# A change to a kernel

A Trainium2 kernel in raw Bass. Each change is traced through the code before it is run; then its result is given, and at the end why.

## The inputs

From the reference program:

~~~python
kernel_name = 'mk_perceiver_d1_seqx_r4_9545d5'
~~~

The reference program's inputs, by name, type and shape:

~~~text
x: float32 [2, 256, 256]
ctx_512: float32 [2, 4096, 128]
L0_xattn_Wq: float32 [256, 256]
L0_xattn_bq: float32 [256]
L0_xattn_Wk: float32 [128, 256]
L0_xattn_bk: float32 [256]
L0_xattn_Wv: float32 [128, 256]
L0_xattn_bv: float32 [256]
L0_xattn_Wo: float32 [256, 256]
L0_xattn_bo: float32 [256]
L0_attn_Wqkv_w: float32 [768, 256]
L0_attn_Wqkv_b: float32 [768]
L0_attn_proj: float32 [24, 16]
L0_attn_out_w: float32 [256, 256]
L0_attn_out_b: float32 [256]
L0_ffn_qw: float32 [256, 256]
L0_ffn_qb: float32 [256]
L0_ffn_kw: float32 [256, 64]
L0_ffn_kb: float32 [64]
L0_ffn_vw: float32 [256, 64]
L0_ffn_vb: float32 [64]
L0_ffn_ow: float32 [256, 256]
L0_ffn_ob: float32 [256]
L0_ffn_gate_w: float32 [256, 8]
L0_ffn_w1: float32 [8, 256, 512]
L0_ffn_w2: float32 [8, 512, 256]
L0_ffn_norm1_w: float32 [256]
L0_ffn_norm2_w: float32 [256]
~~~

## The kernel

This version passes the check below. Parts that the changes do not touch are left out, as marked.

~~~python
from contextlib import ExitStack
import concourse.bass as bass
from concourse import mybir
F32 = mybir.dt.float32
F32R = mybir.dt.float32r
BF16 = mybir.dt.bfloat16
F16 = mybir.dt.float16
ALU = mybir.AluOpType
ACT = mybir.ActivationFunctionType
AX = mybir.AxisListType
P = 128
B, L, D = 2, 256, 256
H, DH = 16, 16
NK, DC = 4096, 128
RT = B * L // P
KT = D // P
GH = 4
NG = B * H // GH
M = 24
E, FF, CAP = 8, 512, 160
TPB = NK // P
VW = DH + 1
# ... lines 23 to 66 left out
def build(nc, t_in, out):
    with ExitStack() as ctx:
        place = {}
        free = [-(-nc.sbuf_base // 64) * 64]
        def sb(name, shape, dt=F32, over=None, off=0):
            n = 2 if dt in (BF16, F16) else 4
            for x in shape[1:]:
                n *= x
            if over is None:
                at = free[0]
                free[0] += -(-n // 32) * 32
            else:
                at = place[over] + off
            place[name] = at
            return nc.alloc_sbuf_tensor_at(name, shape, dt, offset=at)
        def sem(name):
            return ctx.enter_context(nc.semaphore(name))
        ps = ctx.enter_context(nc.psum_tensor("ps", [P, 8, 512], F32))
        identf = sb("identf", [P, P])
        identb = sb("identb", [P, P], BF16)
        onesf = sb("onesf", [P, P])
        X = sb("X", [P, RT, D])
        lnx = sb("lnx", [P, RT, D])
        lnT = sb("lnT", [P, KT, B * L])
# ... lines 91 to 102 left out
        big = sb("big", [P, 2, GH, NK], BF16)
# ... lines 104 to 110 left out
        Vg = sb("Vg", [P, 2, TPB * GH * VW + 32 - VW])
# ... lines 112 to 172 left out
        def link_dve(ins):
            count["dve"] += 1
            ins.then_inc(s_dve_own, 1)
            nc.vector.wait_ge(s_dve_own, count["dve"])
# ... lines 177 to 180 left out
        def link_pool(ins):
            count["pool"] += 1
            ins.then_inc(s_pool_own, 1)
            nc.gpsimd.wait_ge(s_pool_own, count["pool"])
        xin = t_in["x"].rearrange("b (r p) d -> p (b r) d", p=P)
        cin = t_in["ctx_512"].rearrange("b (p t) c -> p b t c", p=P)
        def view(tensor_words, at, shape, dt=F32):
            n = 1
            for x in shape[1:]:
                n *= x
            words = n if dt == F32 else n // 2
            v = tensor_words[:, at:at + words]
            if dt != F32:
                v = v.bitcast(dt)
            if len(shape) == 2:
                return v
            names = "abcd"[:len(shape) - 1]
            return v.rearrange(f"p ({' '.join(names)}) -> p {' '.join(names)}",
                               **{c: x for c, x in zip(names, shape[1:])})
        bigw = big.rearrange("p a j n -> p (a j n)").bitcast(F32)
        ctxw = ctxT.rearrange("p b n -> p (b n)")
        kw_ = kpt.rearrange("p a n -> p (a n)")
        vgw = Vg.rearrange("p g n -> p (g n)")
        ptw = PT.rearrange("p a n -> p (a n)")
        QN = view(bigw, 0, [P, RT, H, P], BF16)
        KN = view(bigw, 4096, [P, RT, H, P], BF16)
        FQ = view(bigw, 8192, [P, RT, H, P], BF16)
        FK = view(bigw, 12288, [P, RT, H, P], BF16)
        wqkvT = view(ctxw, 512, [P, KT, 3 * D])
        projb = view(ctxw, 0, [P, 8 * M])
        w1 = view(ctxw, 0, [P, E, KT, FF])
        w2 = view(bigw, 8192, [P, E, FF // P, D])
        QK = view(kw_, 0, [P, RT, 2 * D])
        fq = view(kw_, 2048, [P, RT, H, M])
        fk = view(kw_, 3584, [P, RT, H, M])
        FKL = view(kw_, 5120, [P, RT, H, M], BF16)
        PG = view(kw_, 0, [P, 2, GH * L])
        As = view(kw_, 2048, [P, RT, H, VW])
        Gs = view(kw_, 3136, [P, RT, H, VW])
        xT = view(vgw, 0, [P, 2, KT, B * L])
        xsq = view(vgw, 2048, [P, RT, 2 * D])
        KSg = view(vgw, 0, [P, 2, 2 * GH * P], BF16)
# ... lines 223 to 229 stand in the diff
        woT2 = view(ptw, 2048, [P, KT, D])
        OTg = view(ptw, 2560, [P, L])
        wn1 = view(ptw, 1024, [P, D])
        wn2 = view(ptw, 1280, [P, D])
        gate = view(ptw, 1536, [P, KT, E])
        lowb = view(ptw, 1600, [P, 2, P], BF16)
        maskq = view(krw, 0, [P, 2, L], F16)
        maskk = view(krw, 256, [P, 2, L], F16)
        wmask = view(krw, 512, [P, 2, L])
        small = Qg.rearrange("p a r n -> p (a r n)")
        identh = sb("identh", [P, P], F16)
        biases = sb("biases", [P, 6 * D + 128])
        s_w2_in = sem("s_w2_in")
        s_proj_in = sem("s_proj_in")
        s_w3_in = sem("s_w3_in")
        s_experts_in = sem("s_experts_in")
        s_wT = sem("s_wT")
# ... lines 247 to 283 left out
        def slot_rows(j, n):
            return slice(64 * (j // 2) + DH * n, 64 * (j // 2) + DH * n + DH)
        def load_slots(sp, g, half):
# ... lines 287 to 289 left out
            elif g == 1 and half == 0:
                sp.wait_ge(s_spare_read, READ_NO["C", 7] + 1)
            ks = slice(2048 * half, 2048 * half + 2048)
            for j in range(GH):
                r = 64 * (g % 2) + DH * j
                for n, part in enumerate(KSL):
                    sp.dma_start(stack[slot_rows(j, n), g % 2, j % 2, ks].bitcast(F32),
                                 kparts[part][r:r + DH, ks]).then_inc(s_slots[g % 2][half], 16)
        def wait_loaded(eng, g, half):
            eng.wait_ge(s_slots[g % 2][half], SPI * (g // 2 + 1))
        def group_rows(pool, g):
# ... lines 301 to 304 left out
            for q in range(2):
# ... lines 306 to 311 left out
                ins = pool.tensor_tensor(slot(1), src, slot(0), ALU.subtract)
# ... lines 313 to 318 left out
        with nc.Block() as block:
            @block.sync
            def _(sp):
# ... lines 322 to 324 left out
                sp.dma_start(X[:, :, :], xin).then_inc(s_x_in, 16)
# ... lines 326 to 334 left out
                for t in range(2):
                    rows = stack[64 * t + SR:64 * t + MR, 0, :, :].bitcast(F32).rearrange("p j (c n) -> p (j c) n", n=512)
                    sp.dma_start(rows[:, 1:16, :],
                                 rows[:, 0:1, :].broadcast_to([MR - SR, 15, 512])).then_inc(s_ones_even, 16)
                for part, made in (("h", s_k_high), ("l", s_k_parts)):
                    sp.wait_ge(made, 4)
                    for j in range(GH):
                        for n in range(len(KSL)):
                            if KSL[n] == part:
                                sp.dma_start(stack[slot_rows(j, n), 0, j % 2, 0:2048].bitcast(F32),
                                             kparts[part][DH * j:DH * j + DH, 0:2048]).then_inc(s_slots[0][0], 16)
            @block.gpsimd
            def _(pool):
                pool.memset(onesf[:, :], 1.0).then_inc(s_const, 1)
                link_pool(pool.memset(identf[:, :], 0.0))
                link_pool(pool.affine_select(out=identf[:, :], in_=identf[:, :], compare_op=ALU.not_equal, fill=1.0,
                                             base=0, pattern=[[-1, P]], channel_multiplier=1))
                pool.tensor_copy(identb[:, :], identf[:, :]).then_inc(s_const, 1)
# ... lines 353 to 356 left out
            def _(act):
# ... lines 358 to 364 left out
                for k in range(KT):
                    act.wait_ge(s_rowsT, k + 1)
                    act.activation(lnT[:, k, :], LB[k], ACT.Copy).then_inc(s_rowsT_read, 1)
                act.wait_ge(s_wk_in, 32)
                for c in range(NCT + 1):
# ... lines 370 to 373 left out
                    if 3 <= c < 3 + RT:
                        act.wait_ge(s_q_made, c - 2)
                        act.activation(qf[:, c - 3, :], QB[(c - 3) % 2], ACT.Copy).then_inc(s_q_read, 1)
            @block.vector
            def _(dve):
# ... lines 379 to 381 left out
                dve.memset(Vg[:, :, :], 1.0).then_inc(s_ones_seed, 1)
                dve.wait_ge(s_x_in, 16)
                row_stats(dve, X)
                dve.tensor_scalar(ve[:, :], mv[:, :, 1], 1e-5, None, ALU.add).then_inc(s_var, 1)
                dve.wait_ge(s_std, 1)
                link_dve(dve.reciprocal(rs[:, :], sd[:, :]))
                for R in range(RT):
                    dve.tensor_scalar(lnx[:, R, :], X[:, R, :], mv[:, R, 0:1], rs[:, R:R + 1],
                                      ALU.subtract, ALU.mult).then_inc(s_rows_normed, 1)
                for c in range(NCT + 1):
# ... lines 392 to 394 left out
                    if c >= 1:
                        dve.wait_ge(s_k_high, c)
                        sl = slice(512 * c - 512, 512 * c)
                        dve.scalar_tensor_tensor(out=kl[:, sl], in0=KB[(c - 1) % 2], scalar=bkc[:, 0:1],
                                                 in1=kh[:, sl], op0=ALU.add,
                                                 op1=ALU.subtract).then_inc(s_k_parts, 1)
            @block.tensor
            def _(pe):
# ... lines 403 to 409 left out
                for c in range(NCT + 1):
# ... lines 411 to 424 left out
                    if 2 <= c < 2 + RT:
                        R = c - 2
                        if R == 0:
                            pe.wait_ge(s_wq_in, 32)
                            pe.wait_ge(s_rowsT_read, KT)
# ... lines 430 to 434 left out
        with nc.Block() as block:
            @block.sync
            def _(sp):
                load_slots(sp, 0, 1)
                sp.wait_ge(s_spare_read, READ_NO["C", 7] + 1)
# ... lines 440 to 467 left out
            def _(pool):
                for k in range(K0, KEND):
                    for kind, i in aux_of(k):
                        if kind == "K":
# ... lines 472 to 478 left out
                            pool.tensor_tensor(kl[:, sl], kr[:, i % 2, :], kh[:, sl], ALU.subtract).then_inc(s_k_parts, 1)
# ... lines 480 to 488 left out
                link_pool(pool.affine_select(out=maskq[:, :, :], in_=maskq[:, :, :], compare_op=ALU.is_ge,
                                             fill=-40000.0, base=0, pattern=[[P, 2], [-1, L]], channel_multiplier=1))
                link_pool(pool.affine_select(out=maskk[:, :, :], in_=maskk[:, :, :], compare_op=ALU.is_ge,
                                             fill=-40000.0, base=0, pattern=[[-P, 2], [1, L]], channel_multiplier=-1))
                link_pool(pool.affine_select(out=wmask[:, :, :], in_=wmask[:, :, :], compare_op=ALU.is_ge,
                                             fill=0.0, base=0, pattern=[[-P, 2], [1, L]], channel_multiplier=-1))
                link_pool(pool.affine_select(out=maskq[:, :, :], in_=maskq[:, :, :], compare_op=ALU.is_ge,
                                             fill=-40000.0, base=128, pattern=[[-P, 2], [1, L]],
                                             channel_multiplier=-1))
                link_pool(pool.affine_select(out=maskk[:, :, :], in_=maskk[:, :, :], compare_op=ALU.is_ge,
                                             fill=-40000.0, base=128, pattern=[[P, 2], [-1, L]],
                                             channel_multiplier=1))
# ... lines 501 to 514 left out
            def _(act):
                for k in range(K0, KEND + 3):
                    for s in (2 * k, 2 * k + 1):
                        if 0 <= s < SPG * NG:
# ... lines 519 to 521 left out
                            act.activation(PTs[s % 4], ST[s % 2], ACT.Exp, scale=SCALE).then_inc(s_probs, 1)
                    if k >= PPG and k % PPG == 0:
# ... lines 524 to 527 left out
                        act.activation(OTs[:, :], ACC[:, 0:L], ACT.Copy).then_inc(s_sums_read, 1)
                    for kind, i in aux_of(k):
                        if kind == "C":
                            act.wait_ge(s_spare_full, AUX_NO[kind, i] + 1)
                            act.activation(ctxT[:, 1, 512 * i:512 * i + 512], aux_bank(kind, i), ACT.Copy).then_inc(s_spare_read, 1)
# ... lines 533 to 538 left out
                        if kind in ("QS", "QT"):
                            act.wait_ge(s_spare_full, AUX_NO[kind, i] + 1)
                            act.activation((QSx if kind == "QS" else QTx)[:, i % 2].rearrange("p a n -> p (a n)"),
                                           aux_bank(kind, i), ACT.Copy).then_inc(s_spare_read, 1)
# ... lines 543 to 554 left out
            def _(dve):
                for k in range(K0, KEND + 3):
                    for n in units_of(k):
# ... lines 558 to 567 left out
                        if u == UPG - 1:
# ... lines 569 to 573 left out
                            dve.tensor_tensor(q[:, :, :, SR + 1], nm_, q[:, :, :, SR], ALU.subtract).then_inc(s_max_parts, 1)
                    for kind, i in aux_of(k):
                        a = AUX_NO[kind, i]
                        if kind == "OT":
# ... lines 578 to 582 left out
                            for q in range(2):
                                ins = dve.tensor_tensor(dst[:, q], o[:, q, :, 0:DH],
# ... lines 585 to 721 left out
        RH = [slice(0, 2), slice(2, 4)]
# ... lines 723 to 755 left out
        def residual_dve(dve, n, r, rows):
            for R in (2 * r, 2 * r + 1):
                dve.wait_ge(s_projected, RT * n + R + 1)
                ins = dve.tensor_tensor(rows[:, R, :], rows[:, R, :], PB[R], ALU.add)
            link_dve(ins)
        def slots_of(T, R, nh, first, step=1, w=DH):
            t = T[:, R, 0:nh, 0:P // w * w].rearrange("p h (s d) -> p h s d", d=w)
            return t[:, :, first:first + step + 1:step, :] if step > 1 else t[:, :, first, :]
        def both(x, nh, w=DH):
# ... lines 765 to 773 left out
        def lower_dve(dve, R, nk, n):
            q_ = QK[:, R, 0:D].rearrange("p (h d) -> p h d", d=DH)
            k_ = QK[:, R, D:D + DH * nk].rearrange("p (h d) -> p h d", d=DH)
            rest = att[:, 2 * (R % 2):2 * (R % 2) + 2, :].rearrange("p a n -> p (a n)")
# ... lines 778 to 824 left out
        with nc.Block() as block:
# ... lines 826 to 858 left out
            def _(dve):
# ... lines 860 to 907 left out
                for b in range(B):
                    ins = dve.tensor_tensor(ksub[:, 2 * b:2 * b + 2], sqs[:, 2 * b:2 * b + 2, 1],
                                            kls[:, b, :].unsqueeze(1).broadcast_to([P, 2, H]), ALU.add)
                link_dve(ins)
                for R in range(RT):
                    ins = dve.tensor_tensor(fk[:, R], logs(0, R), ksub[:, R, :].unsqueeze(2).broadcast_to([P, H, M]),
# ... lines 914 to 978 left out
        base = {n: 0 for n in ts}
        def attention(masked):
# ... lines 981 to 1027 left out
            with nc.Block() as block:
# ... lines 1029 to 1045 left out
                def _(pe):
# ... lines 1047 to 1125 left out
                    def sums(g, k, part):
# ... lines 1127 to 1130 left out
                        if k == 0 and g >= 1:
                            pe.wait_ge(*after("a_accg" if part else "a_acc", g))
# ... lines 1133 to 1140 left out
                        mm.then_inc(ts["a_pg" if part else "a_pv"], 1)
# ... lines 1142 to 1207 left out
                def copy_T(eng, kind, g):
# ... lines 1209 to 1213 left out
                    if uses[n][2] == "act":
                        eng.activation(o, i_, ACT.Copy).then_inc(ts["a_td_act"], 1)
# ... lines 1216 to 1218 left out
                def _(act):
                    def exps(g, k):
# ... lines 1221 to 1223 left out
                        act.activation(PTn[:, k, :], ps[:, 4:6, :], ACT.Exp, scale=SCALE).then_inc(ts["a_exp"], 1)
                    def sums_out(g):
# ... lines 1226 to 1228 left out
                        act.activation(OTs[:, :], ps[:, 6, 0:L], ACT.Copy).then_inc(ts["a_acc"], 1)
# ... lines 1230 to 1234 left out
                    for i in range(NG + 2):
# ... lines 1236 to 1239 left out
                        if masked and o >= 0:
# ... lines 1241 to 1243 left out
                            act.activation(OTg[:, :], ps[:, 7, 0:L], ACT.Copy).then_inc(ts["a_accg"], 1)
# ... lines 1245 to 1248 left out
                        if masked and i < NG:
                            if i >= 2:
                                act.wait_ge(*after("a_s", sg_no["G", i - 2, 1, 1] + 1))
# ... lines 1252 to 1266 left out
                def _(dve):
                    def bank_of(u):
                        return ps[:, SGB[sg_no[u] % len(SGB)], :].rearrange("p (j n) -> p j n", n=L)
                    def maxima(g, q, a):
# ... lines 1271 to 1274 left out
                        dve.tensor_reduce(nmall[:, 2 * b + q, at:at + 2], bank_of(u),
                                          AX.X, ALU.max, negate=True).then_inc(ts["a_sr"], 1)
                    def masked_features(g, k, a):
# ... lines 1278 to 1283 left out
                        dve.tensor_tensor(PG[:, k, 2 * L * a:2 * L * a + 2 * L].rearrange("p (j n) -> p j n", n=L)[:, :, r:L],
                                          bank_of(u)[:, :, r:L],
                                          wmask[:, k, r:L].unsqueeze(1).broadcast_to([P, 2, L - r]),
                                          ALU.mult).then_inc(ts["a_gm"], 1)
                        dve.wait_ge(*after("a_gm", n + 1))
                        dve.sem_inc(ts["a_sr"], 1)
# ... lines 1290 to 1300 left out
                    for i in range(NG + 2):
# ... lines 1302 to 1316 left out
                        if i < NG:
# ... lines 1318 to 1325 left out
                            dve.tensor_tensor(q_[:, :, :, SROWS + 2], nrs, q_[:, :, :, SROWS + 1],
                                              ALU.subtract).then_inc(ts["a_mp"], 1)
# ... lines 1328 to 1363 left out
        with nc.Block() as block:
            @block.vector
            def _(dve):
                link_dve(dve.tensor_scalar(t1, Y, 1e-24, None, ALU.max))
                for R in range(RT):
                    ins = dve.tensor_tensor(t2[:, R, :], qls[:, R, :], kls[:, R // 2, :], ALU.add)
                link_dve(ins)
                dve.sem_inc(s5["c_ln1"], 1)
# ... lines 1372 to 1378 left out
                dve.sem_inc(s5["c_ln1"], 1)
                a_ = [att[:, t, :].rearrange("p r (h d) -> p (r h) d", d=DH) for t in RH]
                link_dve(dve.reciprocal(t3, A16))
                for r in range(2):
                    ins = dve.tensor_tensor(a_[r], heads(As, r), by_head(t3, r), ALU.mult)
# ... lines 1384 to 1388 left out
                for r in range(2):
                    link_dve(dve.tensor_tensor(heads(Gs, r), heads(Gs, r), by_head(t0, r), ALU.mult))
                    dve.tensor_tensor(a_[r], a_[r], heads(Gs, r), ALU.add).then_inc(s_heads_out, 1)
                for r in range(2):
                    residual_dve(dve, 1, r, X)
                    ln_dve(dve, 2, r)
                for R in range(RT + 1):
                    if R < RT:
                        dve.wait_ge(s5["c_v"], R + 1)
                        dve.tensor_tensor(QK[:, R, 0:D + 64], ps[:, R, 0:D + 64], b_qkv3[:, 0:D + 64], ALU.add)\
                           .then_inc(s_qk_read, 1)
                        v_ = V2[:, R, 0:GH * VW].rearrange("p (h d) -> p h d", d=VW)
                        dve.tensor_tensor(v_[:, :, 0:DH], ps[:, R, D + 64:D + 128].rearrange("p (h d) -> p h d", d=DH),
                                          b_qkv3[:, D + 64:D + 128].rearrange("p (h d) -> p h d", d=DH), ALU.add)
# ... lines 1403 to 1421 left out
            def _(pool):
                pool.wait_ge(s_rowsT, 5 * KT)
                pool.wait_ge(s_rows_normed, 3 * RT)
                pool.tensor_tensor(lnx[:, :, :], lnx[:, :, :], b_o3.unsqueeze(1).broadcast_to([P, RT, D]), ALU.add)
# ... lines 1426 to 1428 left out
            def _(pe):
                for r in range(2):
                    pe.wait_ge(s_heads_out, r + 1)
                    rows_T_pe(pe, att, r)
                for R in range(RT):
                    if R % 2 == 0:
                        pe.wait_ge(s_rowsT_read, 6 + R // 2 + 1)
                    project_pe(pe, woT2, R)
                pe.wait_ge(s_w3_in, 128)
                kv = wk.rearrange("p (k n) -> p k n", k=KT)
                for R in range(RT):
                    if R % 2 == 0:
                        r = R // 2
                        pe.wait_ge(s_rows_normed, 2 * RT + 2 * r + 2)
                        rows_T_pe(pe, lnx, r)
                        pe.wait_ge(s_rowsT_read, 8 + r + 1)
                    for lo, hi, w in ((0, D, wq), (D, D + 128, kv)):
                        for k in range(KT):
                            mm = pe.matmul(ps[:, R, lo:hi], lnT[:, k, P * R:P * R + P], w[:, k, :],
# ... lines 1448 to 1455 stand in the diff
            return small[:, at:at + RT]
# ... lines 1457 to 1462 stand in the diff
            t = RH[r]
            half_stats(dve, rows, r)
            link_dve(dve.tensor_tensor(ve[:, t], mv[:, t, 0], mv[:, t, 0], ALU.mult))
            dve.scalar_tensor_tensor(out=ve[:, t], in0=ve[:, t], scalar=1e-6, in1=mv[:, t, 1],
                                     op0=ALU.add, op1=ALU.add).then_inc(s_var, 1)
            dve.wait_ge(s_std, 2 * n + r)
            link_dve(dve.reciprocal(rs[:, t], sd[:, t]))
            for R in (2 * r, 2 * r + 1):
                ins = dve.scalar_tensor_tensor(out=rows[:, R, :], in0=rows[:, R, :], scalar=rs[:, R:R + 1],
                                               in1=wn[:, :], op0=ALU.mult, op1=ALU.mult)
            link_dve(ins)
        with nc.Block() as block:
            @block.sync
            def _(sp):
                sp.dma_start(wn1[:, :], t_in["L0_ffn_norm1_w"].partition_broadcast(P)).then_inc(s7["m_wn"], 16)
                sp.dma_start(wn2[:, :], t_in["L0_ffn_norm2_w"].partition_broadcast(P)).then_inc(s7["m_wn"], 16)
                sp.dma_start(gate[:, :, :], t_in["L0_ffn_gate_w"].rearrange("(k p) e -> p k e", p=P)).then_inc(s7["m_wn"], 16)
                for b, r in enumerate(RH):
                    sp.wait_ge(s7["m_ln"], 3 + b)
                    sp.dma_start(out[b].rearrange("(r p) d -> p r d", p=P), X[:, r, :]).then_inc(s_out_stored, 16)
                sp.wait_ge(s_out_stored, 32)
            @block.gpsimd
            def _(pool):
                link_pool(pool.memset(lowb[:, :, :], 1.0))
                link_pool(pool.affine_select(out=lowb[:, 0, :], in_=lowb[:, 0, :], compare_op=ALU.is_gt, fill=0.0,
# ... lines 1488 to 1494 stand in the diff
                for r in range(2):
                    dve.tensor_tensor(att[:, RH[r], :].rearrange("p r (h d) -> p (r h) d", d=DH), heads(As, r),
                                      by_head(t1, r), ALU.mult).then_inc(s_heads_out, 1)
                dve.wait_ge(s7["m_wn"], 48)
                for r in range(2):
                    residual_dve(dve, 2, r, lnx)
                    rms_dve(dve, 3, r, lnx, wn1)
                    dve.sem_inc(s7["m_ln"], 1)
                dve.wait_ge(s7["m_sg"], 1)
                dve.wait_ge(s7["m_c"], 1)
                for first, (top, Mx) in enumerate(((top1, Ma), (top2, Mb))):
                    link_dve(dve.tensor_reduce(top, pr, AX.X, ALU.max))
                    link_dve(dve.tensor_tensor(tmp, pr, bc(top), ALU.is_equal))
                    link_dve(dve.tensor_tensor(tmp, tmp, ec, ALU.mult))
                    link_dve(dve.tensor_reduce(cm, tmp, AX.X, ALU.max))
# ... lines 1510 to 1544 stand in the diff
                rows_T_act(act, 5, 1)
# ... lines 1546 to 1560 stand in the diff
            def _(pe):
                for r in range(2):
                    pe.wait_ge(s_heads_out, 2 + r + 1)
                    rows_T_pe(pe, att, r)
                for R in range(RT):
                    if R % 2 == 0:
                        pe.wait_ge(s_rowsT_read, 10 + R // 2 + 1)
                    project_pe(pe, wo, R)
                for r in range(2):
                    pe.wait_ge(s7["m_ln"], r + 1)
                    rows_T_pe(pe, lnx, r)
                pe.wait_ge(s_rowsT_read, 7 * KT)
                for R in range(RT):
                    for k in range(KT):
# ... lines 1575 to 1613 stand in the diff
        'L0_ffn_ob', 'L0_ffn_gate_w', 'L0_ffn_w1', 'L0_ffn_w2', 'L0_ffn_norm1_w', 'L0_ffn_norm2_w']
def kernel(**inputs):
    import numpy as _np
    import concourse.bacc as _bacc
    from concourse import mybir as _mybir
    from concourse.bass_utils import run_bass_kernel_spmd as _run
    nc = _bacc.Bacc("TRN2", target_bir_lowering=False, num_devices=1)
    arrays, aps = {}, {}
    for name in _INS:
        a = _np.ascontiguousarray(inputs[name])
        arrays[f"in_{name}_dram"] = a
        aps[name] = nc.dram_tensor(f"in_{name}_dram", a.shape, _mybir.dt.from_np(a.dtype), kind="ExternalInput").ap()
    out = nc.dram_tensor("out_0_dram", (B, L, D), F32, kind="ExternalOutput").ap()
    build(nc, aps, out)
    r = _run(nc, [arrays], core_ids=[0])
    return r.results[0]["out_0_dram"]
~~~

## The check

Each version is built for the chip and then run in the instruction-level simulator with its race detector on. The run must end, and the outputs must be finite and agree with the reference within bounds. A version can fail by a data race, a semaphore race, a deadlock, NaN or inf, wrong values, a read of memory that it has not written, or a refusal by the build. The simulator fills memory that was never written with NaN and refuses most reads of bytes that still belong to an earlier tile.

## Change 1, to the kernel above

~~~diff
--- before.py
+++ after.py
@@ -223,7 +223,6 @@
         FQT = view(vgw, 1024, [P, 2, 2 * GH * P], BF16)
         FKT = view(vgw, 2048, [P, 2, 2 * GH * P], BF16)
         FKLT = view(vgw, 3072, [P, 2, 2 * GH * P], BF16)
-        hT = view(kw_, 0, [P, 2, FF // P, B * L])
         acc = view(ptw, 0, [P, RT, D])
         krw = kr.rearrange("p a n -> p (a n)")
         wraw = view(kw_, 2048, [P, 8, D])
@@ -1448,8 +1447,10 @@
                                            start=(k == 0), stop=(k == KT - 1))
                     mm.then_inc(s5["c_v"], 1)
         attention(False)
-        s7 = {n: sem(n) for n in ("m_wn", "m_ln", "m_lg", "m_sg", "m_M", "m_rk", "m_h", "m_g", "m_y",
-                                  "m_acc", "m_c")}
+        s7 = {n: sem(n) for n in ("m_wn", "m_ln", "m_lg", "m_sg", "m_M", "m_rk", "m_rows_high", "m_rows_low",
+                                  "m_weights", "m_rank1", "m_rankT", "m_rankT_read", "m_onehot", "m_gathered",
+                                  "m_slots", "m_slotsT", "m_slotsT_read", "m_ranks_all", "m_turned", "m_h", "m_g",
+                                  "m_y", "m_y_high", "m_y_low", "m_out", "m_c", "m_c_index")}
         def c8(at):
             return small[:, at:at + RT * E].rearrange("p (r e) -> p r e", e=E)
         def c1(at):
@@ -1457,6 +1458,29 @@
         pr, Ma, Mb, wt, ec, tmp = c8(0), c8(32), c8(64), c8(96), c8(128), c8(160)
         Mbf = small[:, 192:208].bitcast(BF16).rearrange("p (r e) -> p r e", e=E)
         top1, top2, rcp, cm = c1(224), c1(228), c1(232), c1(236)
+        rank1 = c8(256)
+        NT = E + 2
+        GW = D + E
+        G = sb("G", [P, 4, RT, P], F32R, over="big")
+        C = sb("C", [P, NT, B * L], F32R, over="big", off=4 * 2048)
+        yx = sb("yx", [P, 2, 2, D], F32R, over="big", off=4 * 7168)
+        lx = sb("lx", [P, 2, RT, GW], F32R, over="Vg")
+        hT = view(kw_, 0, [P, E, FF // P, CAP])
+        sT = view(kw_, 5120, [P, E, KT, CAP])
+        xg = view(vgw, 2112, [P, 2, GW])
+        slot1 = view(vgw, 2640, [P, CAP])
+        pick = view(vgw, 2800, [P, NT, P], BF16)
+        rankT = view(vgw, 3440, [P, B * L], BF16)
+        ws = view(vgw, 3696, [P, NT])
+        index1 = view(vgw, 3708, [P, 2])
+        FIRST = (8, 0, 1, 2, 3, 9, 4, 5, 6, 7)
+        AFTER = (0, 1, 2, 3, 8, 4, 5, 6, 7, 9)
+        DOWNS = ((), (0,), (1,), (2,), (3, 4), (5,), (6,), (7,), (8, 9))
+        SUMS = ((), (), (0,), (1,), (2,), (3, 4), (5,), (6,), (7, 8, 9))
+        TURNS_AT = tuple((e,) if e < 6 else (2 * e - 6, 2 * e - 5) for e in range(E))
+        UP = [ps[:, 0, 0:2 * CAP], ps[:, 1, 0:2 * CAP]]
+        GB_, CB_, TB_ = ps[:, 2, 0:GW], ps[:, 3, :], ps[:, 3, 0:2 * P]
+        YB_ = [ps[:, 4, 0:D], ps[:, 5, 0:D]]
         def bc(x):
             return x.unsqueeze(2).broadcast_to([P, RT, E])
         def rms_dve(dve, n, r, rows, wn):
@@ -1488,7 +1512,23 @@
                                              base=0, pattern=[[1, P]], channel_multiplier=-1))
                 link_pool(pool.iota(ec[:, :, :], pattern=[[0, RT], [-1, E]], base=E, channel_multiplier=0,
                                     allow_small_or_imprecise_dtypes=True))
+                link_pool(pool.iota(slot1, pattern=[[1, CAP]], base=1, channel_multiplier=0,
+                                    allow_small_or_imprecise_dtypes=True))
+                link_pool(pool.iota(index1[:, 0:1], pattern=[[0, 1]], base=1, channel_multiplier=1,
+                                    allow_small_or_imprecise_dtypes=True))
                 pool.sem_inc(s7["m_c"], 1)
+                link_pool(pool.memset(pick[0:E], 0.0))
+                link_pool(pool.affine_select(out=pick[0:E, 0:E, :], in_=pick[0:E, 0:E, :], compare_op=ALU.not_equal,
+                                             fill=1.0, base=0, pattern=[[-1, E], [0, P]], channel_multiplier=1))
+                rest = pick[0:E, E:NT, :].rearrange("p t (j n) -> p (t j) n", n=CAP - P)
+                link_pool(pool.affine_select(out=rest, in_=rest, compare_op=ALU.not_equal,
+                                             fill=1.0, base=0, pattern=[[-1, E], [0, CAP - P]], channel_multiplier=1))
+                pool.sem_inc(s7["m_c"], 1)
+                for r in range(2):
+                    pool.wait_ge(s7["m_rows_high"], r + 1)
+                    t = RH[r]
+                    pool.tensor_tensor(lx[:, 1, t, 0:D], lnx[:, t, :], lx[:, 0, t, 0:D].bitcast(F32),
+                                       ALU.subtract).then_inc(s7["m_rows_low"], 1)
             @block.vector
             def _(dve):
                 link_dve(dve.reciprocal(t1, A16))
@@ -1510,35 +1550,69 @@
                     link_dve(dve.tensor_tensor(Mx, tmp, bc(cm), ALU.is_equal))
                     if first == 0:
                         link_dve(dve.scalar_tensor_tensor(out=pr, in0=Ma, scalar=-4.0, in1=pr, op0=ALU.mult, op1=ALU.add))
+                link_dve(dve.tensor_tensor(Mbf, Ma, Mb, ALU.add))
+                dve.sem_inc(s7["m_M"], 1)
                 link_dve(dve.scalar_tensor_tensor(out=rcp, in0=top1, scalar=1e-6, in1=top2, op0=ALU.add, op1=ALU.add))
                 link_dve(dve.reciprocal(rcp, rcp))
                 link_dve(dve.tensor_tensor(tmp, Ma, bc(top1), ALU.mult))
                 link_dve(dve.tensor_tensor(wt, Mb, bc(top2), ALU.mult))
+                dve.wait_ge(s7["m_rk"], 1)
+                dve.scalar_tensor_tensor(out=rank1, in0=ps[:, 7, 0:RT * E].rearrange("p (r e) -> p r e", e=E),
+                                         scalar=1.0, in1=Mbf, op0=ALU.add, op1=ALU.mult).then_inc(s7["m_rank1"], 1)
                 link_dve(dve.tensor_tensor(wt, wt, tmp, ALU.add))
                 link_dve(dve.tensor_tensor(wt, wt, bc(rcp), ALU.mult))
-                link_dve(dve.tensor_tensor(Mbf, Ma, Mb, ALU.add))
-                dve.sem_inc(s7["m_M"], 1)
-                dve.wait_ge(s7["m_rk"], 1)
-                link_dve(dve.tensor_scalar(tmp, ps[:, 7, 0:RT * E].rearrange("p (r e) -> p r e", e=E), float(CAP), None,
-                                           ALU.is_lt))
-                link_dve(dve.tensor_tensor(wt, wt, tmp, ALU.mult))
-                link_dve(dve.tensor_copy(acc[:, :, :], lnx[:, :, :]))
-                for e in range(E):
-                    for R in range(RT):
-                        if R % 2 == 0:
-                            dve.wait_ge(s7["m_y"], 2 * e + R // 2 + 1)
-                        y_ = ps[:, 4 + 2 * (e % 2) + R // 2, D * (R % 2):D * (R % 2) + D]
-                        ins = dve.scalar_tensor_tensor(out=acc[:, R, :], in0=y_,
-                                                       scalar=wt[:, R, e:e + 1], in1=acc[:, R, :], op0=ALU.mult,
-                                                       op1=ALU.add)
-                        ins.then_inc(s7["m_acc"], 1)
-                        if e == E - 1 and R % 2 == 1:
-                            r = R // 2
-                            dve.wait_ge(s7["m_acc"], RT * e + R + 1)
-                            rms_dve(dve, 4, r, acc, wn2)
-                            dve.tensor_tensor(X[:, RH[r], :], X[:, RH[r], :], acc[:, RH[r], :],
-                                              ALU.add).then_inc(s7["m_ln"], 1)
-                    dve.wait_ge(s7["m_acc"], RT * (e + 1))
+                link_dve(dve.tensor_copy(lx[:, 0, :, D:GW], wt))
+                dve.tensor_tensor(lx[:, 1, :, D:GW], wt, lx[:, 0, :, D:GW].bitcast(F32),
+                                  ALU.subtract).then_inc(s7["m_weights"], 1)
+                for j in range(4):
+                    q = slice(32 * j, 32 * j + 32)
+                    dve.tensor_scalar(index1[q, 1:2], index1[q, 0:1], float(P - 32 * j), None,
+                                      ALU.add).then_inc(s7["m_c_index"], 1)
+                def one_hot(i):
+                    t = FIRST[i]
+                    if i == 0:
+                        dve.wait_ge(s7["m_rank1"], 1)
+                    if i >= 4:
+                        dve.wait_ge(s7["m_gathered"], i - 3)
+                    if t < E:
+                        o = G[:, i % 4]
+                        n = slot1[:, 0:P].unsqueeze(1).broadcast_to([P, RT, P])
+                        k = rank1[:, :, t].unsqueeze(2).broadcast_to([P, RT, P])
+                    else:
+                        e0 = 4 * (t - E)
+                        o = G[:, i % 4].rearrange("p r (j n) -> p r j n", j=4)
+                        n = slot1[:, P:CAP].unsqueeze(1).unsqueeze(1).broadcast_to([P, RT, 4, CAP - P])
+                        k = rank1[:, :, e0:e0 + 4].unsqueeze(3).broadcast_to([P, RT, 4, CAP - P])
+                    dve.tensor_tensor(o, n, k, ALU.is_equal).then_inc(s7["m_onehot"], 1)
+                def turned(n):
+                    t = AFTER[n]
+                    dve.wait_ge(s7["m_ranks_all"], n + 1)
+                    if n == 0:
+                        dve.wait_ge(s7["m_c_index"], 4)
+                    c = 0 if t < E else 1
+                    dve.tensor_scalar(C[:, t, :], CB_, index1[:, c:c + 1], None, ALU.is_equal).then_inc(s7["m_turned"], 1)
+                def low_part(n):
+                    t = AFTER[n]
+                    dve.wait_ge(s7["m_y_high"], n + 1)
+                    dve.scalar_tensor_tensor(out=yx[:, n % 2, 1, :], in0=YB_[n % 2],
+                                             scalar=ws[:, t:t + 1], in1=yx[:, n % 2, 0, :].bitcast(F32), op0=ALU.mult,
+                                             op1=ALU.subtract).then_inc(s7["m_y_low"], 1)
+                for i in range(4):
+                    one_hot(i)
+                for e in range(E + 1):
+                    if e + 4 < NT:
+                        one_hot(e + 4)
+                    for n in TURNS_AT[e] if e < E else ():
+                        turned(n)
+                    for n in DOWNS[e]:
+                        low_part(n)
+                dve.wait_ge(s7["m_out"], NT)
+                for r in range(2):
+                    t = RH[r]
+                    link_dve(dve.tensor_tensor(acc[:, t, :], ps[:, 6 + r, :].rearrange("p (q n) -> p q n", q=2),
+                                               lnx[:, t, :], ALU.add))
+                    rms_dve(dve, 4, r, acc, wn2)
+                    dve.tensor_tensor(X[:, t, :], X[:, t, :], acc[:, t, :], ALU.add).then_inc(s7["m_ln"], 1)
             @block.scalar
             def _(act):
                 rows_T_act(act, 5, 0)
@@ -1546,15 +1620,59 @@
                 for r in range(2):
                     ln_act(act, 3, r)
                     rows_T_act(act, 6, r)
+                for r in range(2):
+                    act.wait_ge(s7["m_ln"], r + 1)
+                    act.activation(lx[:, 0, RH[r], 0:D], lnx[:, RH[r], :], ACT.Copy).then_inc(s7["m_rows_high"], 1)
                 act.wait_ge(s7["m_lg"], 1)
                 act.activation(pr, ps[:, 6, 0:RT * E].rearrange("p (r e) -> p r e", e=E), ACT.Sigmoid).then_inc(s7["m_sg"], 1)
-                for e in range(E):
-                    for f in range(FF // P):
-                        n = 4 * e + f
-                        act.wait_ge(s7["m_h"], n + 1)
-                        if e >= 2:
-                            act.wait_ge(s7["m_y"], 2 * (e - 1))
-                        act.activation(hT[:, e % 2, f, :], ps[:, n % 4, :], ACT.Gelu).then_inc(s7["m_g"], 1)
+                act.wait_ge(s7["m_rankT"], 1)
+                act.activation(rankT[0:E, :], CB_[0:E, :], ACT.Copy).then_inc(s7["m_rankT_read"], 1)
+                def slots_out(i):
+                    t = FIRST[i]
+                    act.wait_ge(s7["m_gathered"], i + 1)
+                    if i >= 2:
+                        act.wait_ge(s7["m_slotsT"], i - 1)
+                    act.activation(xg[:, i % 2, 0:D], GB_[:, 0:D], ACT.Copy)
+                    if t < E:
+                        ins = act.activation(ws[:, t:t + 1], GB_[:, D + t:D + t + 1], ACT.Copy)
+                    else:
+                        for j in range(4):
+                            q, c = slice(32 * j, 32 * j + 32), D + 4 * (t - E) + j
+                            ins = act.activation(ws[q, t:t + 1], GB_[q, c:c + 1], ACT.Copy)
+                    ins.then_inc(s7["m_slots"], 1)
+                def slotsT_out(i):
+                    t = FIRST[i]
+                    act.wait_ge(s7["m_slotsT"], i + 1)
+                    if t < E:
+                        o, x = sT[:, t, :, 0:P], TB_.rearrange("p (k n) -> p k n", k=KT)
+                    else:
+                        o = sT[:, 4 * (t - E):4 * (t - E) + 4, :, P:CAP]
+                        x = TB_.rearrange("p (k j n) -> p j k n", k=KT, j=4)
+                    act.activation(o, x, ACT.Copy).then_inc(s7["m_slotsT_read"], 1)
+                def high_part(n):
+                    t = AFTER[n]
+                    act.wait_ge(s7["m_y"], n + 1)
+                    act.wait_ge(s7["m_slots"], FIRST.index(t) + 1)
+                    if n >= 2:
+                        act.wait_ge(s7["m_out"], n - 1)
+                    act.activation(yx[:, n % 2, 0, :], YB_[n % 2], ACT.Copy,
+                                   scale=ws[:, t:t + 1]).then_inc(s7["m_y_high"], 1)
+                slots_out(0)
+                for i in range(1, 4):
+                    slots_out(i)
+                    slotsT_out(i - 1)
+                for e in range(E + 1):
+                    if e < E:
+                        for u in range(2):
+                            act.wait_ge(s7["m_h"], 2 * e + u + 1)
+                            act.activation(hT[:, e, 2 * u:2 * u + 2, :], UP[u].rearrange("p (f n) -> p f n", f=2),
+                                           ACT.Gelu).then_inc(s7["m_g"], 1)
+                    if e + 4 < NT:
+                        slots_out(e + 4)
+                    if e + 3 < NT:
+                        slotsT_out(e + 3)
+                    for n in DOWNS[e]:
+                        high_part(n)
                 ln_act(act, 4, 0)
                 ln_act(act, 4, 1)
             @block.tensor
@@ -1575,39 +1693,102 @@
                         mm = pe.matmul(ps[:, 6, E * R:E * R + E], lnT[:, k, P * R:P * R + P], gate[:, k, :],
                                        start=(k == 0), stop=(k == KT - 1))
                 mm.then_inc(s7["m_lg"], 1)
-                def up(e):
-                    for f in range(FF // P):
-                        n = 4 * e + f
-                        if n >= 4:
-                            pe.wait_ge(s7["m_g"], n - 3)
-                        for k in range(KT):
-                            mm = pe.matmul(ps[:, n % 4, :], w1[:, e, k, P * f:P * f + P], lnT[:, k, :],
-                                           start=(k == 0), stop=(k == KT - 1))
-                        mm.then_inc(s7["m_h"], 1)
-                pe.wait_ge(s_experts_in, 256)
-                up(0)
                 pe.wait_ge(s7["m_M"], 1)
                 for R in range(RT):
                     for r in range(R + 1):
                         mm = pe.matmul(ps[:, 7, E * R:E * R + E], lowb[:, 0 if r == R else 1, :], Mbf[:, r, :],
                                        start=(r == 0), stop=(r == R))
                 mm.then_inc(s7["m_rk"], 1)
-                for e in range(E):
-                    if e + 1 < E:
-                        up(e + 1)
+                pe.wait_ge(s7["m_rank1"], 1)
+                for R in range(RT):
+                    mm = pe.transpose(CB_[0:E, P * R:P * R + P], rank1[:, R, :], identf[:, :])
+                mm.then_inc(s7["m_rankT"], 1)
+                def gather(i):
+                    pe.wait_ge(s7["m_onehot"], i + 1)
+                    if i == 0:
+                        pe.wait_ge(s7["m_weights"], 1)
+                        pe.wait_ge(s7["m_rows_high"], 2)
+                        pe.wait_ge(s7["m_rows_low"], 2)
+                    else:
+                        pe.wait_ge(s7["m_slots"], i)
                     for R in range(RT):
-                        if e == 1 and R == 0:
-                            pe.wait_ge(s7["m_acc"], 1)
-                        if R % 2 == 0 and e >= 2:
-                            pe.wait_ge(s7["m_acc"], RT * (e - 1))
-                        if R == 0:
-                            pe.wait_ge(s7["m_g"], 4 * (e + 1))
-                        for f in range(FF // P):
-                            mm = pe.matmul(ps[:, 4 + 2 * (e % 2) + R // 2, 256 * (R % 2):256 * (R % 2) + 256],
-                                           hT[:, e % 2, f, P * R:P * R + P], w2[:, e, f, :],
-                                           start=(f == 0), stop=(f == FF // P - 1))
-                        if R % 2 == 1:
-                            mm.then_inc(s7["m_y"], 1)
+                        for part in range(2):
+                            mm = pe.matmul(GB_, G[:, i % 4, R, :], lx[:, part, R, :],
+                                           start=(R == 0 and part == 0), stop=(R == RT - 1 and part == 1))
+                    mm.then_inc(s7["m_gathered"], 1)
+                def slots_T(i):
+                    pe.wait_ge(s7["m_slots"], i + 1)
+                    if i == 0:
+                        pe.wait_ge(s7["m_rankT_read"], 1)
+                    else:
+                        pe.wait_ge(s7["m_slotsT_read"], i)
+                    if i >= 4:
+                        pe.wait_ge(s7["m_turned"], sum(len(n) for n in TURNS_AT[:i - 3]))
+                    for k in range(KT):
+                        mm = pe.transpose(TB_[:, P * k:P * k + P], xg[:, i % 2, P * k:P * k + P], identf[:, :])
+                    mm.then_inc(s7["m_slotsT"], 1)
+                def ranks_all(e, n):
+                    pe.wait_ge(s7["m_slotsT_read"], min(e + 4, NT))
+                    if n == 0:
+                        pe.wait_ge(s7["m_c"], 2)
+                    else:
+                        pe.wait_ge(s7["m_turned"], n)
+                    pe.matmul(CB_, pick[0:E, AFTER[n], :], rankT[0:E, :], start=True, stop=True)\
+                      .then_inc(s7["m_ranks_all"], 1)
+                def up(e):
+                    pe.wait_ge(s7["m_slotsT_read"], FIRST.index(e) + 1)
+                    for f in range(FF // P):
+                        u = f // 2
+                        if e >= 1 and f % 2 == 0:
+                            pe.wait_ge(s7["m_g"], 2 * (e - 1) + u + 1)
+                        for k in range(KT):
+                            mm = pe.matmul(UP[u][:, CAP * (f % 2):CAP * (f % 2) + CAP], w1[:, e, k, P * f:P * f + P],
+                                           sT[:, e, k, :], start=(k == 0), stop=(k == KT - 1))
+                        if f % 2:
+                            mm.then_inc(s7["m_h"], 1)
+                def down(n):
+                    t = AFTER[n]
+                    o = YB_[n % 2]
+                    pe.wait_ge(s7["m_g"], 2 * (t if t < E else 4 * (t - E) + 3) + 2)
+                    if n >= 2:
+                        pe.wait_ge(s7["m_y_low"], n - 1)
+                    for f in range(FF // P):
+                        if t < E:
+                            mm = pe.matmul(o, hT[:, t, f, 0:P], w2[:, t, f, :], start=(f == 0), stop=(f == FF // P - 1))
+                        else:
+                            for j in range(4):
+                                e = 4 * (t - E) + j
+                                mm = pe.matmul(o[32 * j:32 * j + 32, :], hT[:, e, f, P:CAP], w2[:, e, f, :],
+                                               start=(f == 0), stop=(f == FF // P - 1))
+                    mm.then_inc(s7["m_y"], 1)
+                def combine(n):
+                    t = AFTER[n]
+                    pe.wait_ge(s7["m_y_low"], n + 1)
+                    pe.wait_ge(s7["m_turned"], n + 1)
+                    for R in range(RT):
+                        for part in range(2):
+                            mm = pe.matmul(ps[:, 6 + R // 2, D * (R % 2):D * (R % 2) + D], C[:, t, P * R:P * R + P],
+                                           yx[:, n % 2, part, :], start=(n == 0 and R % 2 == 0 and part == 0),
+                                           stop=(n == NT - 1 and part == 1), skip_group_check=True)
+                    mm.then_inc(s7["m_out"], 1)
+                pe.wait_ge(s_experts_in, 256)
+                gather(0)
+                for i in range(1, 4):
+                    gather(i)
+                    slots_T(i - 1)
+                for e in range(E + 1):
+                    if e < E:
+                        up(e)
+                    if e + 4 < NT:
+                        gather(e + 4)
+                    if e + 3 < NT:
+                        slots_T(e + 3)
+                    for n in TURNS_AT[e] if e < E else ():
+                        ranks_all(e, n)
+                    for n in DOWNS[e]:
+                        down(n)
+                    for n in SUMS[e]:
+                        combine(n)
 _INS = ['x', 'ctx_512', 'L0_xattn_Wq', 'L0_xattn_bq', 'L0_xattn_Wk', 'L0_xattn_bk', 'L0_xattn_Wv', 'L0_xattn_bv',
         'L0_xattn_Wo', 'L0_xattn_bo', 'L0_attn_Wqkv_w', 'L0_attn_Wqkv_b', 'L0_attn_proj', 'L0_attn_out_w',
         'L0_attn_out_b', 'L0_ffn_qw', 'L0_ffn_qb', 'L0_ffn_kw', 'L0_ffn_kb', 'L0_ffn_vw', 'L0_ffn_vb', 'L0_ffn_ow',
~~~

### Trace

1. The hunks, in order.
 - `hT` leaves its first place (`kw_` words 0 to 4096).
 - `s7` grows from 11 to 28 semaphores.
 - New tensors: `G`, `C`, `yx` over `big`; `lx` over `Vg`. New views: `hT`, `sT` in `kw_`; `xg`, `slot1`, `pick`, `rankT`, `ws`, `index1` in `vgw`; `rank1` in `small`. Banks: UP 0 and 1, GB_ 2, CB_/TB_ 3, YB_ 4 and 5, sums 6 and 7.
 - Pool adds `slot1`, `index1`, `pick` and the low half of `lx`.
 - Vector: the old loop over `acc` becomes `one_hot`, `turned`, `low_part` and a final sum.
 - Scalar: `rows_high`, `rankT`, `slots_out`, `slotsT_out`, Gelu, `high_part`.
 - Tensor: `gather`, `slots_T`, `ranks_all`, `up`, `down`, `combine`.

2. Space over `big`. `G` is 4·4·128·4 = 8192 bytes. `C` starts at 8192 and takes 10·512·4 = 20480, ending at 28672 = 4·7168. `yx` takes 4096, ending at 32768. `w2` starts at word 8192, which is byte 32768. They touch without overlap.

3. Space in `Vg`: 2·(2176+15) = 4382 words. `lx` 2112, `xg` to 2640, `slot1` to 2800, `pick` to 3440, `rankT` to 3696, `ws` to 3706, `index1` 3708 to 3710. No overlap. In `kw_`, `hT` ends at 8·4·160 = 5120 and `sT` at 7680. The allocation of `kpt` is left out, but `kparts[part][..., ks]` reaches column 4096 in fp32 for two parts, which suggests 8192 words. The size of `Qg` under `rank1` (words 256 to 288) is left out.

4. Does `hT` overwrite `As` (2048 to 3136) too early? `As` is read by vector before `s_heads_out`. Gelu waits `m_h`, whose `up` follows the tensor queue's waits on `s_heads_out` and `m_M`. Ordered.

5. Routing values. `rank1` = (rank+1)·M, so kept tokens hold 1 to 160. `rankT` is bf16: could rounding create a false match? Integers to 256 are exact and larger ones stay above 160, so none can. Dropping the `is_lt CAP` mask is covered, since slots only run to 160.

6. Overflow tiles, t = 8 and 9. `G` columns are (j n) with n against 129..160. `pick` sets row e at (t j) = e. `index1[:,1]` at partition 32j+m is 32j+m+1+128−32j = 129+m. `slotsT_out` splits 256 columns as k=2, j=4, n=32 into `sT[..., P:CAP]`. `ws[q,t]` reads column D+4(t−E)+j. All five layouts agree.

7. Inputs of `gather(0)`: `m_onehot` 1, `m_weights` 1, `m_rows_high` 2, `m_rows_low` 2. Those cover the four writers of `lx`. The high half is rounded to F32R and the low half subtracts it through `.bitcast(F32)`, so precision is kept.

8. Reuse of `G[:, i % 4]`: `one_hot(4)` waits `m_gathered` 1, so gather(0) has ended; `one_hot(9)` waits 6, so gather(5) has ended. `xg[i%2]`: `slots_out(2)` waits `m_slotsT` 1. GB_: gather(i) waits `m_slots` i. The increment sits on the `ws` copy, after the `xg` copy; the Trainium skill's PSUM page states that the ScalarE queue is strict FIFO, and both are engine instructions.

9. Bank 3 has two kinds of user. Could scalar read TB_ while tensor writes CB_? At e=0, `slots_T(3)` waits `m_slotsT_read` 3, then `ranks_all(0,0)` waits 4. At e=1, `slots_T(4)` waits `m_turned` 1. At e=6, `slots_T(9)` waits 6 and ranks 6 and 7 wait `m_slotsT_read` 10 and `m_turned` 6, 7. Rank transposes precede `slots_T(0)`, which waits `m_rankT_read`. Every handover is held.

10. Is `sT` complete when `up(e)` reads it? `FIRST.index(e)+1` is 2,3,4,5,7,8,9,10. Tile 8 is index 0 and tile 9 index 5, inside the counts for e=0 and e=4. For `up(4)` count 7 means `slotsT_out(6)`, issued by scalar at e=3 and fed by `slots_T(6)` at e=3. `up(7)` needs 10, fed at e=6. No cycle.

11. `down`, `high_part`, `low_part`, `combine`. n=0 at e=1: `m_g` 2, then `m_y` 1, `m_y_high` 1, `m_y_low` 1; combine(0) at e=2 with `m_turned` 1. n=4 at e=4: `m_g` 8 is Gelu of expert 3; `down` waits `m_y_low` 3; `high_part(4)` waits `m_out` 3, which combine(2), at the end of e=4, raises without needing high 4. n=5: `m_out` 4 comes from combine(3), which needs low 3 and `m_turned` 4. Last: `down(9)` waits `m_y_low` 8 from e=7; `high_part(9)` waits `m_out` 8 from combine(7), placed after down(9) and needing `m_turned` 8; combine(9) needs `m_turned` 10, made at e=7. It terminates.

12. `yx` reuse: high(n) waits `m_out` n−1, and low(n) follows `m_y_high`. YB_: `down(n)` waits `m_y_low` n−1, and low ran after high, so both readers are done. Vector and scalar never read one YB_ bank together.

13. Accumulation flags. In `combine`, start is only at n=0, even R, part 0. The R=1 columns then have clear bits and are overwritten, and later trips add. That is the Trainium skill's rule for groups sharing a bank (PSUM page): `first_mm` only on the first matmul, disjoint columns. In `down` for t=8, four groups interleave over f in one bank but in quadrants 0, 32, 64, 96, which the same page calls independent. `up` closes each group before the next start in its bank.

14. Is an output starting at partition 96 legal? The Trainium skill's TensorE page lists starts 0/32/64/96 for column tiles. UP is 320 columns, GB_ 264, CB_ 512, all within a bank. Pool touches only SBUF. Vector instructions have at most one PSUM tensor input: `low_part` YB_, `turned` CB_, `rank1` bank 7.

15. Same-engine chains on vector: `Mbf`, `wt`, `lx` weights are linked; `one_hot(0)` waits `m_rank1`; `turned(0)` waits `m_c_index` 4. From Pool to tensor, `pick` is covered by `m_c` 2 in `ranks_all`. `ws` read by scalar itself waits `m_slots`.

16. Removed waits: `m_acc` and the old `m_y` waits guarded `acc` and the old `hT` halves. `acc` is now written once per half after `m_out` 10, linked. Banks 6 and 7 are first rewritten by combine(0), long after `m_sg` and `m_rank1`. `m_ln` reaches 3 and 4 as before for the stores.

17. The tail: vector waits `m_out` 10, adds bank 6+r to `lnx`, then `rms_dve(4, r)` meets `ln_act(4, r)`, which scalar reaches after its last `high_part`. No cycle there.

18. Semaphores rise by 17; the earlier total is left out. No fault was found in the printed lines. The riskiest access is the shared bank 3, closed by `pe.wait_ge(s7["m_turned"], sum(...))` with `m_slotsT_read`. The residual risk lies in checks on the interleaved quadrant groups and in unseen sizes. The forecast is a pass.

Verdict before the run: it passes the check (chance of passing: 80 in 100).

### Result

The version passed the check. It also gave the right result on a Trainium2 chip.

## Why change 1 passed

A near version failed with a data race:

~~~text
PsumBankConflict: PSUM bank conflict (core 0): Activation READ(ps) and the earlier PE WRITE(ps) both use PSUM bank 5, partitions 0-31, and nothing orders them: the earlier instruction is PE instruction #4451 and engine Activation is only synchronized with PE instructions through #4442.
Prior Instruction I-10880 :  PE Matmult out=[dt.float32@ps_set+2560:[[4096, 32], [1, 256]]] in=[dt.float32@big_67_set+8704:[[16384, 128], [1, 256]], dt.float32@kpt_71_set+448:[[8192, 128], [1, 32]]] start_tensor_calc=False stop_tensor_calc=False tile_size=(128, 32) tile_position=(0, 0) 
[cut]
~~~

From that version to this one:

~~~diff
--- before.py
+++ after.py
@@ -1480,5 +1480,6 @@
         TURNS_AT = tuple((e,) if e < 6 else (2 * e - 6, 2 * e - 5) for e in range(E))
         UP = [ps[:, 0, 0:2 * CAP], ps[:, 1, 0:2 * CAP]]
-        GB_, CB_, TB_, YB_ = ps[:, 2, 0:GW], ps[:, 3, :], ps[:, 4, 0:2 * P], ps[:, 5, :]
+        GB_, CB_, TB_ = ps[:, 2, 0:GW], ps[:, 3, :], ps[:, 3, 0:2 * P]
+        YB_ = [ps[:, 4, 0:D], ps[:, 5, 0:D]]
         def bc(x):
             return x.unsqueeze(2).broadcast_to([P, RT, E])
@@ -1594,5 +1595,5 @@
                     t = AFTER[n]
                     dve.wait_ge(s7["m_y_high"], n + 1)
-                    dve.scalar_tensor_tensor(out=yx[:, n % 2, 1, :], in0=YB_[:, D * (n % 2):D * (n % 2) + D],
+                    dve.scalar_tensor_tensor(out=yx[:, n % 2, 1, :], in0=YB_[n % 2],
                                              scalar=ws[:, t:t + 1], in1=yx[:, n % 2, 0, :].bitcast(F32), op0=ALU.mult,
                                              op1=ALU.subtract).then_inc(s7["m_y_low"], 1)
@@ -1655,5 +1656,5 @@
                     if n >= 2:
                         act.wait_ge(s7["m_out"], n - 1)
-                    act.activation(yx[:, n % 2, 0, :], YB_[:, D * (n % 2):D * (n % 2) + D], ACT.Copy,
+                    act.activation(yx[:, n % 2, 0, :], YB_[n % 2], ACT.Copy,
                                    scale=ws[:, t:t + 1]).then_inc(s7["m_y_high"], 1)
                 slots_out(0)
@@ -1718,12 +1719,16 @@
                 def slots_T(i):
                     pe.wait_ge(s7["m_slots"], i + 1)
-                    if i >= 1:
+                    if i == 0:
+                        pe.wait_ge(s7["m_rankT_read"], 1)
+                    else:
                         pe.wait_ge(s7["m_slotsT_read"], i)
+                    if i >= 4:
+                        pe.wait_ge(s7["m_turned"], sum(len(n) for n in TURNS_AT[:i - 3]))
                     for k in range(KT):
                         mm = pe.transpose(TB_[:, P * k:P * k + P], xg[:, i % 2, P * k:P * k + P], identf[:, :])
                     mm.then_inc(s7["m_slotsT"], 1)
-                def ranks_all(n):
+                def ranks_all(e, n):
+                    pe.wait_ge(s7["m_slotsT_read"], min(e + 4, NT))
                     if n == 0:
-                        pe.wait_ge(s7["m_rankT_read"], 1)
                         pe.wait_ge(s7["m_c"], 2)
                     else:
@@ -1744,5 +1749,5 @@
                 def down(n):
                     t = AFTER[n]
-                    o = YB_[:, D * (n % 2):D * (n % 2) + D]
+                    o = YB_[n % 2]
                     pe.wait_ge(s7["m_g"], 2 * (t if t < E else 4 * (t - E) + 3) + 2)
                     if n >= 2:
@@ -1780,5 +1785,5 @@
                         slots_T(e + 3)
                     for n in TURNS_AT[e] if e < E else ():
-                        ranks_all(n)
+                        ranks_all(e, n)
                     for n in DOWNS[e]:
                         down(n)
~~~

The tightest place is the down-product output. From n = 2 on, the only wait in `down(n)` on readers of its output is `m_y_low` at n−1, which proves that `low_part(n-2)` has ended and says nothing of readers of n−1. With `YB_ = [ps[:, 4, 0:D], ps[:, 5, 0:D]]`, tiles n−1 and n sit in different banks, so that wait is enough.

The near version put both halves in bank 5. Its message names a PE write at `ps_set+2560`, which is 5·512, the even half, with 32 output partitions. `kpt` offset 448 is 2·160+128 and `big` offset 8704 is 8192+2·256, so this is `down(4)`, tile 8, f=2, j=0. The Activation read is likely `high_part(3)` on the other half. `down(4)` follows `down(3)` in `DOWNS[4]`, and its f=2, j=0 matmul is the ninth, matching #4442 to #4451 if #4442 ended `down(3)`. The deciding rule is in the message and in the Trainium skill's PSUM page: guard by bank and quadrant, not by address.

Freeing bank 4 moved `TB_` onto bank 3 beside `CB_`. The `m_rankT_read`, `m_turned` and `m_slotsT_read` waits in `slots_T` and `ranks_all` order both directions there. That layout without those waits was not run.

The trace in hindsight. Step 12 decided it through `m_y_low` n−1, but it never asked about `down(n+1)` beside `high_part(n)`, the overlap that the near version hit; step 1 only lists "YB_ 4 and 5".

Step 1 is false: "`s7` grows from 11 to 28 semaphores"; the new tuple holds 27 names. Step 18 is false for the same reason: "Semaphores rise by 17"; the rise is 16.

Step 16 is also inexact. The old `m_acc` waits on the tensor engine guarded the PSUM output banks 4 to 7 as well, a job that `m_y_low` now does for `YB_`. And "`acc` is now written once per half" is false: the sum writes it and `rms_dve` then rewrites it in place, with the sum linked before it.

Steps 3 and 18 rested on left-out sizes. The message's `kpt` row of 8192 confirms step 3's estimate, and the pass settles the `Qg` size and the semaphore total. Step 7's F32R rounding had no page behind it. The interleaved quadrant groups doubted in step 18 were accepted, and the chip result was right.

To carry over. When double-buffered matmul outputs share or leave a PSUM bank, check each write against the reader of the neighbouring buffer, by bank and quadrant; then check the waits of whatever tensors were merged into one bank to make room.
